# A change to a kernel

A Trainium2 kernel in raw Bass. Each change is traced through the code before it is run; then its result is given, and at the end why.

## The inputs

From the reference program:

~~~python
kernel_name = 'mk_recurrent_d1_jaxref_r2_9564ea'
_drawn_inputs = setup_inputs
def setup_inputs(seed: int=0):
    np.random.seed(seed)
    _w = jnp.asarray
    def _L0_attn_setup():
        import jax, jax.numpy as jnp
        import numpy as np
        D_MODEL = 1024
        N_HEADS = 16
        HEAD_DIM = D_MODEL // N_HEADS
        SCALE = HEAD_DIM ** (-0.5)
        key = jax.random.key(seed)
        ks = jax.random.split(key, 9)
        B, L, D = (4, 2048, D_MODEL)
        s = 1.0 / np.sqrt(D)
        inp = {'x': jax.random.normal(ks[0], (B, L, D), dtype=jnp.float32)}
        inp['Wq'] = jax.random.normal(ks[1], (D, D), dtype=jnp.float32) * s
        inp['bq'] = jnp.zeros((D,), dtype=jnp.float32)
        inp['Wk'] = jax.random.normal(ks[2], (D, D), dtype=jnp.float32) * s
        inp['bk'] = jnp.zeros((D,), dtype=jnp.float32)
        inp['Wv'] = jax.random.normal(ks[3], (D, D), dtype=jnp.float32) * s
        inp['bv'] = jnp.zeros((D,), dtype=jnp.float32)
        inp['Wo'] = jax.random.normal(ks[4], (D, D), dtype=jnp.float32) * s
        inp['bo'] = jnp.zeros((D,), dtype=jnp.float32)
        return inp
    _L0_attn_in = _L0_attn_setup()
    def _L0_ffn_setup():
        import jax, jax.numpy as jnp
        import numpy as np
        E = 8
        K = 2
        CAP = 256
        H = 1024
        F = 4096
        key = jax.random.key(seed)
        ks = jax.random.split(key, 6)
        inp = {'hidden_states': jax.random.normal(ks[0], (2, 512, H), jnp.float32), 'router_w': jax.random.normal(ks[1], (E, H), jnp.float32) * (0.01 / np.sqrt(H)), 'w1': jax.random.normal(ks[2], (F, H), jnp.float32) * (1.0 / np.sqrt(H)), 'b1': jax.random.normal(ks[3], (F,), jnp.float32) * 0.01, 'w2': jax.random.normal(ks[4], (H, F), jnp.float32) * (1.0 / np.sqrt(F)), 'b2': jax.random.normal(ks[5], (H,), jnp.float32) * 0.01}
        return inp
    _L0_ffn_in = _L0_ffn_setup()
    _d = {'L0_attn_x': _L0_attn_in['x'], 'L0_attn_Wq': _L0_attn_in['Wq'], 'L0_attn_bq': _L0_attn_in['bq'], 'L0_attn_Wk': _L0_attn_in['Wk'], 'L0_attn_bk': _L0_attn_in['bk'], 'L0_attn_Wv': _L0_attn_in['Wv'], 'L0_attn_bv': _L0_attn_in['bv'], 'L0_attn_Wo': _L0_attn_in['Wo'], 'L0_attn_bo': _L0_attn_in['bo'], 'L0_ffn_router_w': _L0_ffn_in['router_w'], 'L0_ffn_w1': _L0_ffn_in['w1'], 'L0_ffn_b1': _L0_ffn_in['b1'], 'L0_ffn_w2': _L0_ffn_in['w2'], 'L0_ffn_b2': _L0_ffn_in['b2']}
    _x0 = _d['L0_attn_x']
    _d['L0_attn_x'] = jax.random.normal(jax.random.fold_in(jax.random.key(seed), 1), (4, 1024, 1024), dtype=_x0.dtype)
    del _x0
    return _d
def setup_inputs(seed=0):
    import zlib
    import numpy as np
    out = dict(_drawn_inputs(seed))
    spreads = {'L0_attn_bq': (0.0, 0.432),
     'L0_attn_bk': (0.0, 0.333),
     'L0_attn_bv': (0.0, 0.1),
     'L0_attn_bo': (0.0, 2.0)}
    factors = {'L0_ffn_b1': 8.0, 'L0_ffn_b2': 8.0}
    for name, (base, spread) in spreads.items():
        noise = np.random.default_rng([zlib.crc32(name.encode()), seed]).standard_normal(out[name].shape)
        drawn = base * np.exp(spread * noise) if base else spread * noise
        out[name] = jnp.asarray(drawn.astype(out[name].dtype))
    for name, factor in factors.items():
        out[name] = (out[name] * factor).astype(out[name].dtype)
    return out
~~~

## The kernel

This version passes the check below. Parts that the changes do not touch are left out, as marked.

~~~python
from contextlib import ExitStack
import numpy as np
import concourse.bass as bass
from concourse import mybir
F32 = mybir.dt.float32
F16 = mybir.dt.float16
I32 = mybir.dt.int32
U32 = mybir.dt.uint32
ALU = mybir.AluOpType
ACT = mybir.ActivationFunctionType
AX = mybir.AxisListType
ds = bass.ds
# ... lines 13 to 22 left out
CH = D // P
SLOTS = EXPERTS * CAPACITY
SLOT_TILES = SLOTS // P
BLOCK = 512
# ... lines 27 to 49 left out
C11, C12, C21, C22 = range(4)
DOWN_INTO = (C11, C11, C21, C22, C12, C22, C21)
DOWN_STARTS = (True, True, False, False, False, True, False)
class Chain:
    def __init__(self, eng, sem, base=0):
        self.eng, self.sem, self.base, self.n = eng, sem, base, 0
    def step(self, ins):
        ins.then_inc(self.sem, 1)
        self.n += 1
    def wait(self):
        self.eng.wait_ge(self.sem, self.base + self.n)
    def link(self, ins):
        self.step(ins)
        self.wait()
def apart(eng):
    eng.nop(nofuse=True)
def build(nc, x, x_t, w_kv, router, w_up, w_down, b_k, b_v, b_q, b_o, b_1, b_2, out):
    kvs_dram = nc.dram_tensor("kvs_dram", (CH, P, WIDE), F32, kind="Internal").ap()
    s_dram = nc.dram_tensor("s_dram", (SLOT_TILES, P, D), F32, kind="Internal").ap()
    meta_dram = nc.dram_tensor("meta_dram", (SLOTS, 2), I32, kind="Internal").ap()
    xop_dram = nc.dram_tensor("xop_dram", (7, P, 2, 4, BLOCK), F16, kind="Internal").ap()
    xraw_dram = nc.dram_tensor("xraw_dram", (2, P, 2, 4, 2 * BLOCK), F16, kind="Internal").ap()
    up_dram = nc.dram_tensor("up_dram", (2 * GROUPS, 7, P, 2, BLOCK), F16, kind="Internal").ap()
    up_sums = nc.dram_tensor("up_sums", (2 * GROUPS, P, 4, BLOCK), F32, kind="Internal").ap()
    down_sums = nc.dram_tensor("down_sums", (GROUPS, P, 4, 2 * BLOCK), F32, kind="Internal").ap()
    down_dram = nc.dram_tensor("down_dram", (GROUPS, 7, P, 2, 2, BLOCK), F16, kind="Internal").ap()
    x_tiles = x.rearrange("(t p) d -> t p d", p=P)
    win_dram = kvs_dram.rearrange("c p s -> p c s")
    with ExitStack() as ctx:
        def sb(name, shape, dt):
            return ctx.enter_context(nc.sbuf_tensor(name, shape, dt))
        def sem(name):
            return ctx.enter_context(nc.semaphore(name))
        arena = sb("arena", [P, 33 * 1024], F32)
        xnT = sb("xnT", [P, 2, CH, WIDE], F16)
        wkv = arena[:, 0:16 * 1024].bitcast(F16).rearrange("p (q h e) -> p q h e", q=2 * CH, h=2)
        def part(at, n):
            at += 16
            return arena[:, at * 1024:at * 1024 + n * 1024]
        x_in = [part(u, 1) for u in range(2)]
        x_hl = [part(2 + u, 1).bitcast(F16).rearrange("p (h d) -> p h d", h=2) for u in range(2)]
        xT = [part(4 + u, 1).bitcast(F16).rearrange("p (h c t) -> p h c t", h=2, c=CH) for u in range(2)]
        k_raw, k_exp, v_raw = part(6, 1), part(7, 1), part(8, 1)
        kv_hl = part(9, 1).bitcast(F16).rearrange("p (h e) -> p h e", h=2)
        window = [part(10 + u, 1).rearrange("p (c s) -> p c s", c=CH) for u in range(2)]
        bk_row, bv_row = part(12, 1), part(13, 1)
        sum_ring = [part(n, 1).rearrange("p (b n) -> p b n", b=4) for n in (15, 14, 16)]
        acc = arena[:, 0:8192].rearrange("p (t c e) -> p t c e", t=PAIRS, c=4)
        t_stage = arena[:, 0:8192].bitcast(F16).rearrange("p (i h c s) -> p i h c s", i=4, h=2, c=4)
        US, DS = 4, 3
        spare = sb("spare", [P, BLOCK], F32)
        up_stage = [arena[:, 8192 + BLOCK * u:8192 + BLOCK * (u + 1)] for u in range(US - 1)] + [spare[:, :]]
        down_stage = [arena[:, 9728 + 2 * BLOCK * u:9728 + 2 * BLOCK * (u + 1)] for u in range(DS)]
        b_row = arena[:, 12800:12800 + D]
        up_blocks = arena[:, 13824:13824 + 5 * BLOCK].bitcast(F16).rearrange("p (j h n) -> p j h n", j=5, h=2)
        g_ops = arena[:, 16384:16384 + 14 * BLOCK].bitcast(F16).rearrange("p (i c h s) -> p i c h s", i=7, c=2, h=2)
        g_stage = arena[:, 23552:23552 + 6 * BLOCK].rearrange("p (b s) -> p b s", b=6)
        down_ring = arena[:, 26624:26624 + 14 * BLOCK].bitcast(F16).rearrange("p (j c h e) -> p j c h e", j=7, c=2, h=2)
        xnT_f = xnT[:, :, :, :].rearrange("p h c s -> p (h c s)").bitcast(F32)
        xnT_rows = xnT_f.rearrange("p (r s) -> p r s", r=2 * CH)
        HOLE = BLOCK // 2
        KQ = 3
        kvq = [xnT_rows[:, 8 + 2 * u:10 + 2 * u, HOLE:2 * HOLE] for u in range(2)]
        copy_a = xnT_rows[:, 0:8, SLOTS // 2:WIDE // 2]
        copy_b = xnT_rows[:, 8:16, SLOTS // 2:WIDE // 2]
        def up_ring(j):
            if j < 5:
                return up_blocks[:, j, :, :]
            return xnT[:, 0, 2 * (j - 5):2 * (j - 5) + 2, BLOCK:2 * BLOCK]
        X_AT = {"11": (0, 0), "21": (4, 0), "22": (4, BLOCK), "T3": (0, 3 * BLOCK), "T1": (0, 2 * BLOCK),
                "T2": (4, 2 * BLOCK), "T4": (4, 3 * BLOCK)}
        X_NAMES = list(X_AT)
        def x_op(name):
            c, s = X_AT[name]
            return xnT[:, :, c:c + 4, s:s + BLOCK]
        def x_sum(half, s, b):
            if half:
                return t_stage[:, 2 * s + b]
            return x_op((("T1", "T3"), ("T4", "T2"))[s][b])
        UP_AT = {"11": 0, "12": 1, "22": 2, "S1": 0, "S4": 1, "S2": 2, "S3": 3}
# ... lines 130 to 135 stand in the diff
            UNITS += [("up", k, c) for k in (2 * n + 3, 2 * n + 4) if k < 2 * GROUPS for c in range(2)]
        def stored(eng, units):
            for u in range(3):
                last = [i for i in range(units) if i % 3 == u][-1:]
                for i in last:
                    eng.wait_ge(sum_stored[u], 16 * (i // 3 + 1))
        G_STAGE = {"11": 0, "12": 1, "S4": 1, "22": 2, "21": 3, "S3": 3, "S2": 4, "S1": 5}
        def g_block(name):
            return g_stage[:, G_STAGE[name], :]
        def in_rows(a):
            return a.rearrange("p (r s) -> p r s", r=8)
        def in_halves(a):
            return a.rearrange("p (r s) -> p r s", r=2)
        def fs(i, half):
            if half:
                return xnT_rows[:, 4 + i % 4 + 8 * (i // 4), 0:1024]
            return arena[:, 8192 + 1024 * (i % 4):8192 + 1024 * (i % 4 + 1)]
        WL = 7
        def table(at, name_dims, **dims):
            n = int(np.prod(list(dims.values())))
            at += 1024 * CH
            return xnT_f[:, at:at + n].rearrange(name_dims, **dims)
        N4 = TOPK * EXPERTS * TILES
        by_choice = dict(k=TOPK, e=EXPERTS, t=TILES)
        totals = table(0, "p (k e t) -> p k e t", **by_choice)
        running = table(N4, "p (k e t) -> p k e t", **by_choice)
        place = table(2 * N4, "p (k e t) -> p k e t", **by_choice)
        run_mask = table(3 * N4, "p (a t) -> p a t", a=TOPK * EXPERTS, t=TILES)
        top_v = table(4 * N4, "p (t e) -> p t e", t=TILES, e=EXPERTS)
        top_i = table(4 * N4 + 256, "p (t e) -> p t e", t=TILES, e=EXPERTS).bitcast(U32)
        chosen = xnT_f[:, 1024 * CH + 4 * N4 + 512:1024 * CH + 4 * N4 + 768].bitcast(F16)\
            .rearrange("p (k e t) -> p k e t", **by_choice)
        sums_x = table(4 * N4 + 768, "p (t e) -> p t e", t=TILES, e=EXPERTS + 1)
        iota_i = xnT_f[:, 1024 * CH + 4 * N4 + 1100:1024 * CH + 4 * N4 + 1100 + P].bitcast(I32)
        ones_f = xnT_f[:, 1024 * CH + 4 * N4 + 1300:1024 * CH + 4 * N4 + 1300 + P]
        top_f = table(4 * N4 + 1500, "p (k t) -> p k t", k=TOPK, t=TILES)
        by_expert = [xnT_f[:, 12288 + BLOCK * u:12288 + BLOCK * (u + 1)] for u in range(2)]
        meet = xnT_f[:, 13312:13312 + EXPERTS + 1]
        xt_in = [xnT_f[:, 4 * 1024 * u:4 * 1024 * (u + 1)].rearrange("p (c t) -> p c t", c=CH) for u in range(2)]
        kv_stage = [xnT_f[:, 13824 + 1024 * c:13824 + 1024 * (c + 1)] for c in range(3)] + [part(n, 1) for n in (10, 11, 14, 15)]
        kv_first = part(16, 1).bitcast(F16).rearrange("p (h e) -> p h e", h=2)
        x_hl_third = part(14, 1).bitcast(F16).rearrange("p (h d) -> p h d", h=2)
        x_hl_fourth = xnT[:, LO, 5:7, BLOCK:3 * BLOCK]
        ident = sb("ident", [P, P], F16)
        nident = sb("nident", [P, P], F16)
        before = xnT_f[:, 13568:13568 + P // 2].bitcast(F16)
        ones = xnT_f[:, 13632:13632 + P // 2].bitcast(F16)
        iota = spare[:, 0:P]
        select = [spare[:, P * (u + 1):P * (u + 1) + P // 2].bitcast(F16) for u in range(2)]
        upto = [spare[:, P * 3 + P // 2 * u:P * 3 + P // 2 * (u + 1)].bitcast(F16) for u in range(2)]
        rw_f = xnT_f[:, 16896:16896 + CH * GROUP].rearrange("p (c e) -> p c e", c=CH)
        no_sums = xnT_f[:, 17152:17152 + P]
        rw_sum = sb("rw_sum", [P, EXPERTS], F32)
        routing = sb("routing", [P, 2 * TILES * EXPERTS + 2 * TOPK * TILES], F32)
        logits = routing[:, 0:TILES * EXPERTS].rearrange("p (t e) -> p t e", e=EXPERTS)
        small = routing[:, TILES * EXPERTS:2 * TILES * EXPERTS].rearrange("p (n t) -> p n t", t=TILES)
        keep, prob = (routing[:, 2 * TILES * EXPERTS + u * TOPK * TILES:2 * TILES * EXPERTS + (u + 1) * TOPK * TILES]
                      .rearrange("p (k t) -> p k t", k=TOPK) for u in range(2))
        kvq.append(routing[:, 0:BLOCK].rearrange("p (r s) -> p r s", r=2))
        bq_c = sb("bq_c", [P, CH], F32)
        b1_c = sb("b1_c", [P, F // P], F32)
        zero_c = sb("zero_c", [P, 1], F16)
        nothing = part(16, 1)[:, 0:BLOCK // 2]
        rw_in = table(0, "p (c e) -> p c e", c=CH, e=EXPERTS)
        rw_chunks = table(N4, "p (e o) -> p e o", e=EXPERTS, o=1)
        bn = [sb(f"bn{u}", [P, 2, 6], F32) for u in range(2)]
        mv = [sb(f"mv{u}", [P, 2], F32) for u in range(2)]
        act_scratch = sb("act_scratch", [P, 1], F16)
        root = [sb(f"root{u}", [P, 4], F32) for u in range(2)]
        rstd = [sb(f"rstd{u}", [P, 1], F32) for u in range(2)]
        rstd_t = sb("rstd_t", [P, TILES + 2], F32)
        z = sb("z", [P, TILES], F32)
        kept_h = sb("kept_h", [P, TILES], F16)
        rank = sb("rank", [P, TILES + 2], F32)
        rank_kept = sb("rank_kept", [P, TILES + 2], F32)
        slot_i = sb("slot_i", [P, TILES], I32)
        start_i = sb("start_i", [P, TILES + 2], I32)
        loops_f = sb("loops_f", [P, 2], F32)
        loops_i = sb("loops_i", [P, 2], I32)
        meta = sb("meta", [P, TILES, 2], I32)
# ... lines 216 to 239 left out
        sum_loaded, sum_stored = [sem(f"sum_loaded{u}") for u in range(3)], [sem(f"sum_stored{u}") for u in range(3)]
# ... lines 241 to 244 left out
        kv_summed, sums_read = sem("kv_summed"), sem("sums_read")
# ... lines 246 to 353 left out
        def _(sp):
# ... lines 355 to 427 left out
            def turn_after(t, u):
# ... lines 429 to 432 left out
                sp.dma_start(xT[1 - u][:, :, :, :].rearrange("p h c t -> p (h c) t"),
                             x_hl[1 - u][:, :, :].rearrange("p h d -> p (h d)"), transpose=True)\
# ... lines 435 to 449 left out
            def load_up_op(a):
# ... lines 451 to 455 left out
                if name[0] == "S":
                    stored(sp, UNITS.index(("up", k, 1)) + 1)
                src = (up_sums if name[0] == "S" else w_up)[k, :, UP_AT[name], :]
                sp.dma_start(up_at(a), src).then_inc(up_loaded[a % US], 16)
            def load_down_op(d):
# ... lines 461 to 464 left out
                if name[0] == "T":
                    stored(sp, UNITS.index(("down", n, 3)) + 1)
# ... lines 467 to 546 left out
                    save_up(2 * n + 4, (3, 4, 5))
                    save_down(n + 1, (3,))
                    save_up(2 * n + 4, (6,))
                    save_down(n + 1, [j for j in (4, 5, 6) if j not in behind_adds(2 * n + 4)])
                else:
                    save_down(n + 1, (4,))
            for j in range(7):
                sp.wait_ge(up_done, 7 * (2 * GROUPS - 1) + j + 1)
                if j == 0:
                    sp.wait_ge(xsum_saved, 64)
                    sp.wait_ge(x11_saved, 32)
                    sp.wait_ge(xraw_saved, 32)
                name = B_OF[UP[j]]
                c, s = X_AT[name]
                for h in (HI, LO):
                    src = (xop_dram[X_NAMES.index(name), :, h] if name[0] == "T"
                           else xraw_dram[c // 4][:, h, :, s:s + BLOCK])
                    sp.dma_start(x_op(name)[:, h], src).then_inc(x_loaded[j], 16)
                sp.wait_ge(up_saved[j], 16 * (2 * GROUPS - 2))
                sp.dma_start(up_ring(j), up_dram[weights_of(2 * GROUPS), j]).then_inc(up_w[j], 16)
            save_down(GROUPS - 1, (5, 6))
            sp.wait_ge(s_stored, 64)
            load_s(0, range(PAIRS))
            sp.wait_ge(down_added, 14 * (GROUPS - 1))
            load_row(b_2)
            for j in range(7):
                sp.wait_ge(down_saved[j], 16 * GROUPS)
            load_down(GROUPS)
            n0, k0 = GROUPS, 2 * GROUPS
            load_up(k0 + 1)
            load_up(k0 + 2)
            def load_up_again(k):
                if k == 2 * AGAIN:
                    for i in range(PAIRS):
                        sp.wait_ge(fin_stored[i], 32)
                for j in range(7):
                    load_up_op(7 * (2 * GROUPS + k % 2) + j)
            for n in range(n0, STEPS):
                if n < STEPS - 1:
                    (load_up_again if n + 1 == AGAIN else load_up)(2 * n + 3)
                    load_down(n + 1)
                    if n == n0:
                        load_row(b_o)
                    if n < STEPS - 2:
                        (load_up_again if n + 2 == AGAIN else load_up)(2 * n + 4)
                else:
                    sp.wait_ge(up_done, 7 * QUADS)
                    sp.wait_ge(s_stored, 128)
                    load_s(1, range(PAIRS))
            for i in range(HALF_TILES):
                sp.wait_ge(fs_loaded[i], 32)
        @block.gpsimd
        def _(pool):
            ch = Chain(pool, pool_consts)
            nc.gpsimd.memset(rw_f[:, :, EXPERTS:EXPERTS + 1], 1.0)
            ch.step(nc.gpsimd.memset(rw_f[:, :, EXPERTS + 1:GROUP], 0.0))
            ch.step(nc.gpsimd.memset(ones_f, 1.0))
            nc.gpsimd.memset(no_sums, 0.0).then_inc(win_ready, 1)
            nc.gpsimd.memset(ones[:, :], 1.0)
            nc.gpsimd.memset(zero_c[:, :], 0.0)
            nc.gpsimd.memset(nident[:, :], 0.0)
            nc.gpsimd.memset(rstd_t[:, :], 0.0)
            nc.gpsimd.memset(rank[:, TILES:TILES + 2], 0.0)
            nc.gpsimd.memset(rank_kept[:, TILES:TILES + 2], -1.0)
            nc.gpsimd.memset(run_mask[:, :, :], 1.0)
            nc.gpsimd.memset(go_on[:, :], 1.0)
            nc.gpsimd.iota(iota_i, [[1, P]], base=0, channel_multiplier=0)
            nc.gpsimd.iota(meta[:, :, 0], [[P, TILES]], base=0, channel_multiplier=1)
            nc.gpsimd.memset(meta_s[:, :, 0], NO_ROW)
            nc.gpsimd.memset(meta_s[:, :, 1], 0)
            ch.link(nc.gpsimd.memset(ident[:, :], 0.0))
            for t in range(0, TILES + 2, SEQ_TILES):
                nc.gpsimd.memset(go_on[:, t:t + 1], 0.0)
            nc.gpsimd.memset(run_mask[:, :, 0:1], 0.0)
            nc.gpsimd.affine_select(out=before[:, :], in_=ones[:, :], pattern=[[1, P]], compare_op=ALU.is_gt,
                                    fill=0.0, base=0, channel_multiplier=-1)
            ch.link(nc.gpsimd.affine_select(out=ident[:, :], in_=ident[:, :], pattern=[[-1, P]],
                                            compare_op=ALU.not_equal, fill=1.0, base=0,
                                            channel_multiplier=1))
            nc.gpsimd.affine_select(out=nident[:, :], in_=nident[:, :], pattern=[[-1, P]],
# ... lines 627 to 632 stand in the diff
                src = w_up[n] if kind == "up" else w_down[n].rearrange("p (b c) n -> p b (c n)", b=4)
                pool.dma_start(unit_at(u), src[:, :, c * (BLOCK // 2):(c + 1) * (BLOCK // 2)]).then_inc(sum_loaded[u % 3], 16)
            def store_unit(u):
                kind, n, c = UNITS[u]
                to = up_sums[n] if kind == "up" else down_sums[n]
                pool.wait_ge(sum_made, 4 * u + 4)
                pool.dma_start(to[:, :, c * (BLOCK // 2):(c + 1) * (BLOCK // 2)], unit_at(u)).then_inc(sum_stored[u % 3], 16)
            def up_unit(u):
                w11, w12, w22, w21 = (unit_at(u)[:, b, :] for b in range(4))
                pool.wait_ge(sum_loaded[u % 3], 16 * (u // 3 + 1))
                nc.gpsimd.tensor_tensor(w21, w11, w21, ALU.subtract).then_inc(sum_made, 1)
                pool.wait_ge(sum_made, 4 * u + 1)
                nc.gpsimd.tensor_tensor(w22, w22, w21, ALU.subtract).then_inc(sum_made, 1)
                pool.wait_ge(sum_made, 4 * u + 2)
                nc.gpsimd.tensor_tensor(w11, w22, w11, ALU.add).then_inc(sum_made, 1)
                nc.gpsimd.tensor_tensor(w12, w12, w22, ALU.subtract).then_inc(sum_made, 1)
            def down_unit(u):
                w11, w12, w22, w21 = (unit_at(u)[:, b, :] for b in range(4))
                pool.wait_ge(sum_loaded[u % 3], 16 * (u // 3 + 1))
                nc.gpsimd.tensor_tensor(w12, w22, w12, ALU.subtract).then_inc(sum_made, 1)
                pool.wait_ge(sum_made, 4 * u + 1)
                nc.gpsimd.tensor_tensor(w11, w12, w11, ALU.add).then_inc(sum_made, 1)
                pool.wait_ge(sum_made, 4 * u + 2)
                nc.gpsimd.tensor_tensor(w22, w22, w11, ALU.subtract).then_inc(sum_made, 1)
                nc.gpsimd.tensor_tensor(w21, w21, w11, ALU.subtract).then_inc(sum_made, 1)
            def make_unit(u):
                if UNITS[u][0] == "up":
                    up_unit(u)
                else:
                    down_unit(u)
                store_unit(u)
# ... lines 664 to 679 stand in the diff
                for c, added in sums:
                    pool.wait_ge(down_added, 14 * n + added)
                    tile = HALF_TILES * half + PAIRS * (c // 2)
                    e = slice((c % 2) * BLOCK, (c % 2 + 1) * BLOCK)
                    pool.dma_start(s_dram[tile:tile + PAIRS, :, e].rearrange("t p e -> p t e"), acc[:, :, c, :])\
                      .then_inc(s_stored, 16)
            FIRST_SUMS, LAST_SUMS = ((C11, 4), (C12, 10)), ((C22, 12), (C21, 14))
            out_rows = out.rearrange("(n r p) d -> n p r d", n=8, p=8)
            x_rows = x.rearrange("(n r p) d -> n p r d", n=8, p=8)
            pool.wait_ge(meta_ready, 1)
            pool.wait_ge(meta_filled, 16)
            for i, n in enumerate((0, 1, 2, 3, 4, 5, 6, 8)):
                if n > FFN_GROUPS - 1:
                    save_s(FFN_GROUPS - 1, FIRST_SUMS + LAST_SUMS)
                for p in range(8):
                    pool.wait_ge(down_done, 28 * n + 4 * min(p, 6) + 4)
                    if p < 4:
                        t = 4 * i + p
                        pool.indirect_dma_start(
                            meta_dram, bass.IndirectOffsetOnAxis(ap=slot_i[:, t:t + 1].bitcast(U32), axis=0),
                            meta[:, t, :], None, bounds_check=SLOTS - 1, oob_is_err=False).then_inc(meta_stored, 16)
                    pool.dma_start(out_rows[i, p], x_rows[i, p]).then_inc(copied, 16)
                    u = in_time + 2 * i + p // 4
                    if u < len(UNITS):
                        if p % 4 == 0:
                            if u == in_time:
                                pool.wait_ge(xsum_done, 32)
                            else:
                                pool.wait_ge(sum_stored[(u - 1) % 3], 16 * ((u - 1) // 3 + 1))
                            load_unit(u)
                        elif p % 4 == 2:
                            make_unit(u)
            pool.wait_ge(meta_stored, 16 * TILES)
            pool.dma_start(meta_s[:, :, :], meta_dram.rearrange("(t p) c -> p t c", p=P)).then_inc(meta_loaded, 16)
            def add_rows(half, i):
                st = HALF_TILES * half + i
                pool.wait_ge(fin_ready, HALF_TILES + LAST_TILES.index(i) + 1 if half else i + 1)
                pool.indirect_dma_start(
                    out, bass.IndirectOffsetOnAxis(ap=meta_s[:, st, 0:1].bitcast(U32), axis=0), fs(i, half), None,
                    bounds_check=TOKENS - 1, oob_is_err=False, compute_op=ALU.add).then_inc(fin_stored[i % PAIRS], 16)
            pool.wait_ge(meta_loaded, 16)
            pool.wait_ge(copied, 16 * 64)
            for i in range(PAIRS):
                add_rows(0, i)
            for i in range(PAIRS, HALF_TILES):
                pool.wait_ge(fin_stored[i - PAIRS], 16)
                pool.dma_start(fs(i, 0), s_dram[i]).then_inc(fs_loaded[i], 16)
            for i in range(PAIRS, HALF_TILES):
                add_rows(0, i)
            save_s(GROUPS + FFN_GROUPS - 1, FIRST_SUMS + LAST_SUMS)
            pool.wait_ge(up_done, 7 * QUADS)
            pool.wait_ge(s_stored, 128)
            for i in range(PAIRS, HALF_TILES):
                pool.dma_start(fs(i, 1), s_dram[HALF_TILES + i]).then_inc(fs_loaded[i], 16)
            for i in LAST_TILES:
                add_rows(1, i)
            for i in range(PAIRS):
                pool.wait_ge(fin_stored[i], 64)
        @block.scalar
        def _(act):
            act.dma_start(rw_in, router).then_inc(router_loaded, 16)
            def copy(dst, src):
                return nc.scalar.activation(dst, src, ACT.Copy)
            def high_wkv(*qs):
                for q in qs:
                    act.wait_ge(wkv_loaded[q % WL], 16 * (q // WL + 1))
                    nc.scalar.activation(wkv[:, q, HI, :], kv_stage[q % WL], ACT.Copy, scale=WS).then_inc(wkv_hi, 1)
            def high_x(u, n, to):
                act.wait_ge(kx_ready, n)
                nc.scalar.activation(to[:, HI, :], x_in[u], ACT.Copy, scale=XS).then_inc(kxhi_ready, 1)
            def copy_scores(b):
                act.wait_ge(scores_done, b + 1)
                if b >= 2:
                    act.wait_ge(logits_done, b - 1)
                copy(by_expert[b % 2], scores(b % 2)).then_inc(scores_read, 1)
            def copy_turned(t, h):
                act.wait_ge(front_done, turned(t, h))
                copy(xT[t % 2][:, h, :, :], all_chunks(TRANSPOSED[t][h])).then_inc(front_read, 1)
            def copy_kept(t, h, at, src=None):
                act.wait_ge(front_done, kept_in(t, h))
                apart(act)
                copy(xnT[:, h, :, at], all_chunks(src or KEPT[h])).then_inc(front_read, 1)
            def exp_k(t, half):
                act.wait_ge(proj_read, 4 + 4 * t + half + 1)
                act.wait_ge(kv_ready, 2 * t + half + 1)
                e = slice(half * BLOCK, (half + 1) * BLOCK)
                nc.scalar.activation(k_exp[:, e], k_raw[:, e], ACT.Exp)
                nc.scalar.activation(k_raw[:, e], k_raw[:, e], ACT.Relu).then_inc(kexp_ready, 1)
            def high_kv(t, half, to):
                act.wait_ge(kv_ready, 2 + 2 * t + half + 1)
                e = slice(half * BLOCK, (half + 1) * BLOCK)
                nc.scalar.activation(to[:, HI, e], v_raw[:, e], ACT.Copy, scale=KVS).then_inc(kvhi_ready, 1)
            high_wkv(0, 1)
            high_x(0, 1, x_hl[0])
            high_wkv(2)
            copy_scores(0)
            copy_turned(0, HI)
            copy_turned(0, LO)
            high_wkv(3, 4, 5, 6, 7)
            high_x(1, 2, x_hl[1])
            copy_scores(1)
            high_wkv(8)
            copy_turned(1, HI)
            high_wkv(9)
            copy_turned(1, LO)
            exp_k(0, 0)
            exp_k(0, 1)
            high_wkv(10, 11)
            copy_scores(2)
            high_wkv(12, 13, 14)
            copy_scores(3)
            high_wkv(15)
            split_ready(act, 12)
            high_x(0, 3, x_hl_third)
            copy_scores(4)
            copy_scores(5)
            high_kv(0, 0, kv_first)
            high_kv(0, 1, kv_first)
            copy_scores(6)
            exp_k(1, 0)
            copy_scores(7)
            exp_k(1, 1)
            copy_turned(2, HI)
            split_ready(act, 15)
            high_x(1, 4, x_hl_fourth)
            copy_turned(2, LO)
            high_kv(1, 0, kv_hl)
            high_kv(1, 1, kv_hl)
            act.wait_ge(tables_ready, 1)
            copy_kept(0, HI, slice(0, P))
            copy_kept(0, LO, slice(0, P))
            act.wait_ge(tables_ready, 2)
            at = act.value_load(start_i[0:1, 2:3], min_val=0, max_val=SLOTS)
            copy_kept(1, HI, ds(at, P))
            copy_kept(1, LO, ds(at, P))
            exp_k(2, 0)
            at = act.value_load(start_i[0:1, 3:4], min_val=0, max_val=SLOTS)
# ... lines 817 to 830 stand in the diff
            with act.Fori(0, tails) as n:
                at = nc.s_assert_within(kept + n * P, 0, SLOTS)
                for h in (HI, LO):
                    copy(xnT[:, h, :, ds(at, P)], zero_c[:, :].unsqueeze(2).to_broadcast((P, CH, P)))
            copy(act_scratch[:, :], zero_c[:, :]).then_inc(x_filled, 1)
            act.wait_ge(x_filled, 1)
            def tile(t, u):
                exp_k(t, 0)
                at = act.value_load(start_i[0:1, ds(t + 2, 1)], min_val=0, max_val=SLOTS)
                copy_kept(t + 1, HI, ds(at, P), kept_bank(u, HI))
                exp_k(t, 1)
                copy_kept(t + 1, LO, ds(at, P), kept_bank(u, LO))
                high_x(u, t + 3, x_hl[u])
                high_kv(t, 0, kv_hl)
                high_kv(t, 1, kv_hl)
            tile(3, 1)
            pairs = act.value_load(loops_i[0:1, 0:1], min_val=3, max_val=TILES // 2)
            with act.Fori(2, pairs) as g:
                for u in range(2):
                    tile(2 * g + u, u)
            act.wait_ge(biases_loaded, 32)
            def high_x_sum(i):
                half, s, c, b = 1 - i // 16, i % 16 // 8, i % 8 // 2, i % 2
                act.wait_ge(xsum_done, X_ORDER.index(i) + 1)
                nc.scalar.activation(x_sum(half, s, b)[:, HI, c, :], out_bank(2 * c + b), ACT.Copy).then_inc(xsum_hi, 1)
            def high_up(k, j):
                a = split_up(k, j)
                act.wait_ge(up_loaded[a % US], 16 * (a // US + 1))
                if k:
                    act.wait_ge(up_done, 7 * (k - 1) + j + 1)
                    if 2 < k < 2 * GROUPS:
                        act.wait_ge(up_saved[j], 16 * (k - 2))
                nc.scalar.activation(up_ring(j)[:, HI, :], up_at(a), ACT.Copy, scale=WM).then_inc(up_hi, 1)
            def high_down(n, j):
                d = 7 * n + j
                act.wait_ge(down_loaded[d % DS], 16 * (d // DS + 1))
                if n:
                    act.wait_ge(down_done, 28 * (n - 1) + 4 * j + 4)
                    act.wait_ge(down_saved[j], 16 * n)
                elif j == 4:
                    stored(act, len(UNITS) - LATE_UNITS)
                nc.scalar.activation(down_ring[:, j, :, HI, :], down_stage[d % DS].rearrange("p (c n) -> p c n", c=2),
                                     ACT.Copy, scale=WM).then_inc(down_hi, 1)
            def keep_product(k, i, dst, j):
                act.wait_ge(up_done, 7 * k + j + 1)
                src = chain_bank(k)
                nc.scalar.activation(dst, in_rows(src), ACT.Copy).then_inc(copy_ready, 1)
            def keep_p1(k):
                if k:
                    act.wait_ge(quad_sum, 4 * (k - 1) + 3)
                keep_product(k, 0, copy_a, UP.index(1))
            def keep_p16(k):
                if k:
                    act.wait_ge(quad_sum, 4 * (k - 1) + 2)
                keep_product(k, 1, copy_b, UP.index(6))
            def keep_p165(k):
                act.wait_ge(quad_sum, 4 * k + 1)
                keep_product(k, 2, copy_a, UP.index(5))
            KVQS = [(k, i) for k in range(QUADS) if is_attention(k // 2) for i in range(4)]
            KVQ_HALF = len(KVQS) // HALVES
            def load_kvq(a):
                k, i = KVQS[a]
                if a >= KQ:
                    act.wait_ge(ctx_ready, a - KQ + 1)
                name = VALUES[i]
                act.dma_start(kvq[a % KQ], kvs_dram[f_chunk(k, name), :, slots(k, name)]
                              .rearrange("p (r s) -> p r s", r=2)).then_inc(kvq_loaded[a % KQ], 16)
            def load_ahead(k, i):
                a = 4 * attention_quad(k) + i
                ahead = a + KQ - 1
                if a % KVQ_HALF and ahead // KVQ_HALF == a // KVQ_HALF:
                    load_kvq(ahead)
            def value(k, i):
                name = VALUES[i]
                if is_attention(k // 2) and i < 3:
                    load_ahead(k, i)
                if name == "21":
                    act.wait_ge(up_done, 7 * k + UP.index(3) + 1)
                    if k:
                        act.wait_ge(g_lo, made_count(k - 1, "S3"))
# ... lines 911 to 965 left out
            def quad(k):
# ... lines 967 to 1031 left out
                if k % (2 * GROUPS) == 2 * FFN_GROUPS - 2:
                    if half == 0:
# ... lines 1034 to 1036 left out
                        stored(act, len(UNITS))
# ... lines 1038 to 1072 left out
        def _(dve):
# ... lines 1074 to 1179 left out
            low_x(0, 1, x_hl[0])
# ... lines 1181 to 1189 left out
            low_x(1, 2, x_hl[1])
# ... lines 1191 to 1290 left out
            def sums(u, t, last=False):
                dve.wait_ge(kv_summed, t)
# ... lines 1293 to 1305 left out
            def tile(t, u, g):
# ... lines 1307 to 1315 left out
                low_x(u, t + 3, x_hl[u])
# ... lines 1317 to 1340 left out
            low_x(0, 5, x_hl[0])
# ... lines 1342 to 1656 left out
        def _(pe):
# ... lines 1658 to 1712 left out
            turn(0, HI, x_hl[0])
            pe.wait_ge(kxlo_ready, 1)
            turn(0, LO, x_hl[0])
# ... lines 1716 to 1726 left out
            turn(1, HI, x_hl[1])
# ... lines 1728 to 1730 left out
            turn(1, LO, x_hl[1])
# ... lines 1732 to 1792 left out
            def sum_kv(u, par, src=kv_hl):
# ... lines 1794 to 1797 left out
                ins.then_inc(kv_summed, 1)
            def tile(t, u, turns):
# ... lines 1800 to 1806 left out
                keep_x(t + 1, HI, x_hl[1 - u], 1 - u, kept_bank(u, HI))
                project(u, t, 1)
                pe.wait_ge(sums_read, t)
                keep_x(t + 1, LO, x_hl[1 - u], 1 - u, kept_bank(u, LO))
# ... lines 1811 to 1813 left out
            keep_x(0, HI, x_hl[0], 0)
            keep_x(0, LO, x_hl[0], 0)
# ... lines 1816 to 1820 left out
            keep_x(1, HI, x_hl[1], 1)
            project_chunks(0, 2, range(1, 2))
            pe.wait_ge(front_read, kept_in(0, LO))
            keep_x(1, LO, x_hl[1], 1)
# ... lines 1825 to 1857 left out
            keep_x(4, HI, x_hl[0], 0, kept_bank(1, HI))
            project(1, 3, 2)
            pe.wait_ge(sums_read, 3)
            keep_x(4, LO, x_hl[0], 0, kept_bank(1, LO))
# ... lines 1862 to 2023 left out
~~~

## The check

Each version is built for the chip and then run in the instruction-level simulator with its race detector on. The run must end, and the outputs must be finite and agree with the reference within bounds. A version can fail by a data race, a semaphore race, a deadlock, NaN or inf, wrong values, a read of memory that it has not written, or a refusal by the build. The simulator fills memory that was never written with NaN and refuses most reads of bytes that still belong to an earlier tile.

## Change 1, to the kernel above

~~~diff
--- before.py
+++ after.py
@@ -130,6 +130,9 @@
         DOWN_AT = {"11": 0, "22": 2, "21": 3, "T2": 0, "T3": 1, "T1": 2, "T4": 3}
         LATE_UNITS = 12
         late_sums = xnT_rows[:, 8:12, HOLE:2 * HOLE]
+        EARLY_UNITS = 3
+        early_sums = [xnT_rows[:, 0:4, HOLE:2 * HOLE], xnT_rows[:, 0:4, 2 * HOLE:3 * HOLE],
+                      xnT_rows[:, 4:8, HOLE:2 * HOLE]]
         UNITS = [("up", k, c) for k in range(3) for c in range(2)]
         for n in range(GROUPS):
             UNITS += [("down", n, c) for c in range(4)]
@@ -627,6 +630,8 @@
                                     compare_op=ALU.not_equal, fill=-1.0, base=0, channel_multiplier=1).then_inc(const_ready, 1)
             pool.dma_start(meta_dram.rearrange("(p t) c -> p t c", p=P), meta_s[:, :, :]).then_inc(meta_filled, 16)
             def unit_at(u):
+                if u < EARLY_UNITS:
+                    return early_sums[u]
                 return late_sums if u >= len(UNITS) - LATE_UNITS else sum_ring[u % 3]
             def load_unit(u):
                 kind, n, c = UNITS[u]
@@ -664,16 +669,19 @@
             in_time = len(UNITS) - LATE_UNITS
             pool.wait_ge(wkv_ready, 14)
             pool.wait_ge(chosen_ready, TOKEN_BLOCKS)
-            load_unit(0)
+            for u in range(EARLY_UNITS + 1):
+                load_unit(u)
+            for u in range(EARLY_UNITS):
+                make_unit(u)
             pool.wait_ge(front_done, kept_in(2, LO))
-            load_unit(1)
-            for u in range(in_time):
+            load_unit(EARLY_UNITS + 1)
+            make_unit(EARLY_UNITS)
+            pool.wait_ge(kv_summed, 1)
+            load_unit(EARLY_UNITS + 2)
+            for u in range(EARLY_UNITS + 1, in_time):
                 make_unit(u)
                 if u + 2 < in_time:
-                    if u == 0:
-                        pool.wait_ge(kv_summed, 1)
-                    else:
-                        pool.wait_ge(sum_stored[(u - 1) % 3], 16 * ((u - 1) // 3 + 1))
+                    pool.wait_ge(sum_stored[(u - 1) % 3], 16 * ((u - 1) // 3 + 1))
                     load_unit(u + 2)
             def save_s(n, sums):
                 half = n // GROUPS
@@ -817,14 +825,15 @@
             copy_kept(2, HI, ds(at, P))
             copy_kept(2, LO, ds(at, P))
             exp_k(2, 1)
+            high_x(0, 5, x_hl[0])
             at = act.value_load(start_i[0:1, 4:5], min_val=0, max_val=SLOTS)
             copy_kept(3, HI, ds(at, P), kept_bank(0, HI))
             copy_kept(3, LO, ds(at, P), kept_bank(0, LO))
-            high_x(0, 5, x_hl[0])
             act.wait_ge(kv_summed, 2)
             high_kv(2, 0, kv_hl)
             high_kv(2, 1, kv_hl)
             act.wait_ge(rows_turned[1], 32)
+            stored(act, EARLY_UNITS)
             act.wait_ge(tables_ready, 3)
             kept = act.value_load(start_i[0:1, TILES + 1:TILES + 2], min_val=0, max_val=SLOTS)
             tails = act.value_load(loops_i[0:1, 1:2], min_val=1, max_val=SLOT_TILES + 1)
~~~

### Trace

1. Diff, hunk by hunk.
 - Hunk 1 adds `EARLY_UNITS = 3` and three fp32 views `early_sums` inside `xnT_rows`, rows 0:4 and 4:8.
 - Hunk 2 makes `unit_at(u)` return `early_sums[u]` for u = 0, 1, 2.
 - Hunk 3 reorders the Pool prologue. Loads 0..3 are issued together, then makes 0..2. After `front_done` come load 4 and make 3, and after `kv_summed` comes load 5. The loop starts at u = 4. It touches `sum_loaded[0..2]`, `sum_stored[0..2]`, `sum_made` and ring parts 15, 14, 16.
 - Hunk 4 (Activation) moves `high_x(0, 5, x_hl[0])` ahead of the `start_i[4]` load and `copy_kept(3, ...)`, and adds `stored(act, EARLY_UNITS)` before the tail fill.

2. Sizes. `kv_stage`, `rw_f` and `no_sums` reach fp32 offset 17152 + 128 = 17280. `copy_a` must hold 512 fp32 in 8 rows, so WIDE/2 − SLOTS/2 = 64. With SLOTS 2048, WIDE is 2176, a row is 1088 fp32 and the total is 17408. Row and count agree with `xnT_f`.

3. Addresses of the new views:
 - `early_sums[0]`: 256..512, 1344..1600, 2432..2688, 3520..3776.
 - `early_sums[1]`: 512..768, 1600..1856, 2688..2944, 3776..4032.
 - `early_sums[2]`: 4608..4864, 5696..5952, 6784..7040, 7872..8128.

 The three are disjoint. Does the last reach the routing tables? They start at `1024 * CH` = 8192, and 8128 is below that. `by_expert` (12288) and `kv_stage` (13824) are clear too. `x_hl_fourth` is in the LO half, away from rows 0..7 if LO is 1; that constant is left out, although `up_ring` and `late_sums` suit this reading.

4. Earlier owner of 0..8191: `xt_in[0]` and `xt_in[1]`, input of the router scores. Pool waits `chosen_ready, TOKEN_BLOCKS` before the loads. Choices of all blocks need all scores, so the matmuls that read `xt_in` should be over. The DVE increment is in left-out lines.

5. Later owner: `copy_kept`. fp32 256 is slot 512. Tile t starts at no more than 128·t, so tile 3 ends at most at slot 384 + 128 = 512, just short of the new views. The tail fill and tile 4 can go past it. Both follow `stored(act, EARLY_UNITS)` on the Activation queue. Its argument gives i = 0, 1, 2, hence waits `sum_stored[0..2] >= 16`. Position is right; whether the value 16 means what it should is taken up in step 10.

6. Operand legality. Each view is [P, 4, 256] fp32 in SBUF, the shape of a ring slot, with partitions from dim 0 only. Pool `tensor_tensor` may use it, and the DMA's last dim is contiguous. Bytes are written by the load before being read.

7. Ring slots. Unit 3 uses `sum_ring[0]` (part 15) after `wkv_ready, 14`, as unit 0 did. Unit 4 uses part 14 (`x_hl_third`) after `kept_in(2, LO)`, and unit 5 uses part 16 (`kv_first`) after `kv_summed, 1`. These are the same slots behind the same waits. In the loop, u = 4 makes unit 4, waits `sum_stored[0] >= 32` and loads unit 6 into part 15; 32 is the full count of stores 0 and 3. u = 5 waits `sum_stored[1] >= 32` and loads 7. The size constants are left out, but from the shapes there are 6 + 40 + 34 = 80 units and `in_time` is 68. Middle, u = 30: wait `sum_stored[2] >= 160`, unit 29, load 32. Last load is at u = 65, unit 67. Slot reuse is guarded.

8. `sum_loaded` in the prologue. `load_unit(0)` and `load_unit(3)` both carry `.then_inc(sum_loaded[u % 3], 16)` with u % 3 = 0. No wait stands between them:
 `for u in range(EARLY_UNITS + 1): load_unit(u)`.
 Then `make_unit(0)` runs `pool.wait_ge(sum_loaded[0], 16 * (0 // 3 + 1))`, i.e. 16, with up to 32 increments in flight. Can unit 3's increments count toward that 16? The Trainium skill, DMA page, says each transfer issued from Pool posts sixteen separate +1s from engines that finish independently, and that two DMAs in flight on one semaphore can let a wait pass before the first has landed. It asks for one semaphore per in-flight slot. It also says nothing orders DMAs across the 16 engines, so issuing both from the Pool queue does not help. For example, 13 increments of unit 0 plus 3 of unit 3 open the wait while three engines' share of `early_sums[0]` is still missing.

9. Did the old order have this? There loads 0, 1, 2 took semaphores 0, 1, 2, and load 3 was issued at u = 1, after `make_unit(0)` had already passed its wait and after `sum_stored[0] >= 16`. So at most one load per semaphore was outstanding. The change removes exactly that order. Units 1 and 2 are clean: loads 4 and 5 come after their waits.

10. `sum_stored`, same question. Store 0 increments `sum_stored[0]` by 16. `make_unit(3)` issues store 3 on the same semaphore. Between them Pool waits on loads, `sum_made` and `front_done`, never on `sum_stored[0]`. Activation's `sum_stored[0] >= 16` can therefore be met by a mix of stores 0 and 3. Units 1 and 4 share `sum_stored[1]`, and 2 and 5 share `sum_stored[2]`; Pool's first wait there is for 32, or 48 of nothing earlier. The mix of stores 0 and 3 is a second fault of the same kind.

11. Hunk 4's move. `high_x(0, 5, ...)` waits `kx_ready >= 5` before `copy_kept(3)`. `x_hl[0]` was last used for tile 0, and `copy_kept(0, LO)` has already waited for PE's read of it. Could DVE's fifth increment need `copy_kept(3)`'s `front_read`? The DVE lines are left out, so no cycle can be shown. The new `stored` wait cannot cycle through Pool makes 0..2: they depend on `wkv_ready` and `chosen_ready`, both upstream.

12. Weighing. Address choices, ring reuse and operand shapes hold. The fault met first is `make_unit(0)`'s wait for 16 on `sum_loaded[0]` while loads 0 and 3 are both outstanding; the code alone shows it on every schedule as a wait that different increments can meet. The `sum_stored` mix follows. A data race on `early_sums[0]` is its consequence, but the semaphore finding should be named first. The forecast is a semaphore race. The remaining doubt is whether the detector treats transfers of one Pool queue as ordered.

Verdict before the run: it fails with a semaphore race (chance of passing: 14 in 100).

### Result

The version failed with a semaphore race.

~~~text
SemaphoreRace: Pool (I-2076) waits for semaphore $142 sum_loaded0 >= 16, which can be met by Pool (I-2071) (incremented it to 16) and also by Pool (I-2074) (incremented it to 32): on hardware the wait may pass after either.
~~~

## Trying a fix

Step 8 found it: Pool I-2071 and I-2074 are loads 0 and 3, taking `sum_loaded0` to 16 and 32 before I-2076 waits for 16. Load 3 must follow `make_unit(0)`. Step 10's same slip on `sum_stored` needs the three early stores awaited before store 3.

~~~diff
--- before.py
+++ after.py
@@ -670,10 +670,12 @@
             pool.wait_ge(wkv_ready, 14)
             pool.wait_ge(chosen_ready, TOKEN_BLOCKS)
-            for u in range(EARLY_UNITS + 1):
+            for u in range(EARLY_UNITS):
                 load_unit(u)
             for u in range(EARLY_UNITS):
                 make_unit(u)
+            load_unit(EARLY_UNITS)
             pool.wait_ge(front_done, kept_in(2, LO))
             load_unit(EARLY_UNITS + 1)
+            stored(pool, EARLY_UNITS)
             make_unit(EARLY_UNITS)
             pool.wait_ge(kv_summed, 1)
~~~

Load 3 now follows the wait of `make_unit(0)`, and loads 4 and 5 already followed theirs. `stored(pool, EARLY_UNITS)` waits for 16 on each `sum_stored`, so stores 3, 4 and 5 come after the increments that Activation's waits count. Those stores need nothing later, so the new wait adds no cycle. What remains is the moved `high_x(0, 5, x_hl[0])` and the views' owners in left-out lines, which the first fault may have hidden. Chance of passing: 83 in 100.

The patched version passed the check.

The run confirms the patched version in the simulator (it was not run on a chip); no run tested the `stored` line alone. The patch cures both counts but orders more than needed. "Step 10's same slip on `sum_stored` needs the three early stores awaited before store 3" is too strong: store 3 needs at most store 0. Load 3's overlap with makes 0 to 2 is given up.

## Why change 1 failed

The deciding rule is on the Trainium skill's DMA page: engines finish independently and each posts its own +1, so two transfers in flight on one semaphore can fill each other's count. Before the change, load 3 came after `make_unit(0)` and after the wait for store 0.

A chip could be harmed too: early completions of load 3 could open the wait while part of `early_sums[0]` is still missing, and Pool would sum stale data (not run on a chip).

The trace in hindsight. The forecast was right. Step 8 decided it, with step 9 naming what protected the old order. One slip: step 10 says Pool's first wait on those semaphores is "for 32, or 48 of nothing earlier"; the first Pool waits on `sum_stored[0]`, `[1]` and `[2]` are all for 32, at u = 4, 5 and 6.

Step 10's second fault is real by the code: store 3 was ordered neither after Activation's wait for 16 on `sum_stored[0]` nor after the increments that this wait counts. The first run stopped before it; the patched version does not have it. Step 12's doubt, whether one Pool queue counts as ordered, is settled for the checker by the message. Steps 4 and 11 rested partly on left-out DVE lines, and step 3 on the unseen value of `LO`.

To carry over. When transfers share semaphores in rotation, check each wait, for loads and stores alike and on every engine that waits. A transfer whose increments the wait does not count must be ordered after that wait, or after the increments that it does count.
